# A change to a kernel

A Trainium2 kernel in raw Bass. Each change is traced through the code before it is run; then its result is given, and at the end why.

## The inputs

The reference program's inputs, by name, type and shape:

~~~text
x: float32 [8, 128, 256]
ctx_2048: float32 [8, 128, 256]
L0_attn_norm_w: float32 [256]
L0_attn_wq: float32 [2048, 256]
L0_attn_wk: float32 [2048, 256]
L0_attn_wv: float32 [2048, 256]
L0_attn_wo: float32 [256, 2048]
L0_attn_qA: float32 [16, 256]
L0_attn_qB: float32 [2048, 16]
L0_attn_kA: float32 [16, 256]
L0_attn_kB: float32 [2048, 16]
L0_attn_vA: float32 [16, 256]
L0_attn_vB: float32 [2048, 16]
L0_attn_oA: float32 [16, 2048]
L0_attn_oB: float32 [256, 16]
L0_xattn_time_decay: float32 [256]
L0_xattn_time_first: float32 [256]
L0_ffn_gate_cp: float32 [2033]
L0_ffn_up_cp: float32 [2033]
L0_ffn_down_cp: float32 [2033]
~~~

## The kernel

This version passes the check below. Parts that the changes do not touch are left out, as marked.

~~~python
from contextlib import ExitStack
import concourse.bass as bass
from concourse import mybir
F32 = mybir.dt.float32
F32R = mybir.dt.float32r
BF16 = mybir.dt.bfloat16
I32 = mybir.dt.int32
ALU = mybir.AluOpType
ACT = mybir.ActivationFunctionType
AX = mybir.AxisListType
P = 128
B, T, D = 8, 128, 256
H, DH = 16, 128
# ... lines 14 to 16 left out
PAIRS = H // 2
GROUPS = 2
GB = B // GROUPS
GT = GB * T
DC = D // P
UNITS = PAIRS * GROUPS * 2
# ... lines 23 to 28 left out
NO_STATE = -1e38
FORGET = -2e38
MASKED = -3e38
RING = 4
# ... lines 33 to 35 left out
BLK_LQK0, BLK_Q3, BLK_K3, BLK_V1, BLK_LQK1 = 13, 14, 15, 16, 18
# ... lines 37 to 45 left out
def block_at(p, k):
    if isinstance(p, int) and p == PAIRS - 1 and k > BLK_LQK0:
        k -= 1
    return FIRST_BLOCKS + PAIR_BLOCKS * p + k
def mid_at(p, k):
    return FIRST_MIDS + PAIR_MIDS * p + MID[k]
def bank_user_before(p, k):
    if k >= RING:
        return block_at(p, k - RING)
    if isinstance(p, int) and p == 0:
        return [0, 4, 5, 3][k]
    return block_at(p - 1, {0: BLK_V1, 1: BLK_V1 + 1, 2: BLK_LQK1, 3: BLK_K3}[k])
def wait_for(engine, sem, count):
    if isinstance(count, int) and count <= 0:
        return
    engine.wait_ge(sem, count)
def decoder_layer(nc, x, ctx_t, small, consts, lora_a, lora_b, w_qkv, w_o, knots, spline, piece, out):
    with ExitStack() as stack:
# ... lines 64 to 69 left out
        x_raw = sb("x_raw", [P, B, D])
# ... lines 71 to 75 left out
        sm = sb("sm", [P, 3, DC])
# ... lines 77 to 87 left out
        w_sum = sb("w_sum", [P, 2, 512])
# ... lines 89 to 109 left out
        coef_lo = sb("coef_lo", [96, 2, CHUNK], F32R)
        made = sb("made", [P, 3, CHUNK])
        fw = [[sb(f"fw{w}_{part}", [P, COLUMNS], F32R) for part in ("hi", "lo")] for w in range(3)]
        squares = sb("squares", [P, D])
        sum_sq = sb("sum_sq", [P, B])
        mean_sq = sb("mean_sq", [P, B])
        rms_inv = sb("rms_inv", [P, B])
        half = sb("half", [P, B])
        stats = sb("stats", [P, 2, GB, 6])
        mean_var = sb("mean_var", [P, 2, GB, 2])
        var_eps = sb("var_eps", [P, 2, GB])
        ln_inv = sb("ln_inv", [P, 2, GB])
# ... lines 122 to 129 stand in the diff
        y_t = [k_t[1], straight[0]]
        den_inv = straight[1]
        num = turned[0]
        den = turned[1]
        new_v = pt
        gated = [prob[0], prob[1]]
        th = [v_now[0][:, 0:2, :], v_now[0][:, 2:4, :]]
        ring = [ps(f"ring{n}") for n in range(RING)]
# ... lines 138 to 144 stand in the diff
        stored = sem("stored")
        squared, rms_step, rms_ready, x_normed = sem("squared"), sem("rms_step"), sem("rms_ready"), sem("x_normed")
        half_set = sem("half_set")
        small_cast, phi_cast = sem("small_cast"), sem("phi_cast")
        la_hi_ready, la_ready = sem("la_hi_ready"), sem("la_ready")
        blk_full, blk_mid, blk_free = sem("blk_full"), sem("blk_mid"), sem("blk_free")
        lb_hi_ready, lb_ready = sem("lb_hi_ready"), sem("lb_ready")
        w_hi_ready, w_ready = sem("w_hi_ready"), sem("w_ready")
        coef_made, coef_hi_ready, coef_ready = sem("coef_made"), sem("coef_hi_ready"), sem("coef_ready")
        piece_due = sem("piece_due")
        fw_hi_ready, fw_ready = sem("fw_hi_ready"), sem("fw_ready")
        turned_ready, q_ready, k_ready = sem("turned_ready"), sem("q_ready"), sem("k_ready")
# ... lines 157 to 164 left out
        exts_set = sem("exts_set")
        decay_exp = sem("decay_exp")
        x1t_full, k_copied = sem("x1t_full"), sem("k_copied")
        top_ready, peak_ready, aa_ready, bb_ready = sem("top_ready"), sem("peak_ready"), sem("aa_ready"), sem("bb_ready")
        e_old_arg, e_new_arg, keep_arg, add_k_arg = sem("e_old_arg"), sem("e_new_arg"), sem("keep_arg"), sem("add_k_arg")
# ... lines 170 to 175 left out
        x2t_full, x2t_hi, x2t_ready = sem("x2t_full"), sem("x2t_hi"), sem("x2t_ready")
# ... lines 177 to 189 left out
        def _(sp):
# ... lines 191 to 213 left out
            for g in range(GROUPS):
                sp.dma_start(x_raw[:, GB * g:GB * g + GB, :], x_view[:, GB * g:GB * g + GB, :]).then_inc(got_x, 16)
# ... lines 216 to 225 left out
            with sp.Fori(0, PAIRS - 1) as i:
                sp.wait_ge(blk_free, block_at(i, BLK_LV) + 1)
# ... lines 228 to 232 left out
                sp.wait_ge(blk_free, block_at(i, BLK_LWO) + 1)
                load_wo(i + 1)
                sp.wait_ge(blk_free, block_at(i, BLK_GEN + 2) + 1)
                load_piece(i + 1)
            out_view = out.rearrange("b t d -> t b d")
            for g in range(GROUPS):
                sp.wait_ge(ln_ready, GB * (4 + g + 1))
                sp.dma_start(out_view[:, GB * g:GB * g + GB, :], x_raw[:, GB * g:GB * g + GB, :]).then_inc(stored, 16)
            sp.wait_ge(stored, 16 * GROUPS)
        @block.tensor
        def _(pe):
# ... lines 244 to 248 left out
            def bank_for(p, k):
                wait_for(pe, blk_free, bank_user_before(p, k) + 1)
                return ring[k % RING]
# ... lines 252 to 272 left out
            def project(p, c, m):
                g, hh = c // 2, c % 2
                wait_for(pe, w_ready, 4 * p + 1 + hh)
# ... lines 276 to 281 left out
            def values(p, g):
                wait_for(pe, w_ready, 4 * p + 3)
                for j in range(2):
                    bank = bank_for(p, (BLK_V0, BLK_V1)[g] + j)
# ... lines 286 to 299 left out
            def scores(u, par):
# ... lines 301 to 303 left out
                pe.matmul(s_bank[:, :], ident_b[:, :], mask_b[:, :].unsqueeze(1).to_broadcast([P, GB, T]),
                          start=True, stop=False)
                for b in range(GB):
                    mm = pe.matmul(s_bank[:, T * b:T * b + T], q_t[par][:, b, :], k_t[par][:, b, :],
                                   start=False, stop=b == GB - 1)
                mm.then_inc(scores_ready, 1)
            def turn_probs(u, par):
                wait_for(pe, prob_ready, u + 1)
                wait_for(pe, ot_ready, u)
                for b in range(GB):
                    mm = pe.transpose(to_bank[:, T * b:T * b + T], prob[par][:, b, :], ident)
                mm.then_inc(pt_full, 1)
            def probs_v(u, p, c):
                g, hh = c // 2, c % 2
                wait_for(pe, pt_ready, u + 1)
                wait_for(pe, blk_free, block_at(p, (BLK_V0, BLK_V1)[g] + 1) + 1)
                for b in range(GB):
                    mm = pe.matmul(to_bank[:, T * b:T * b + T], v_now[g][:, b, DH * hh:DH * hh + DH], pt[:, b, :],
                                   start=True, stop=True)
                mm.then_inc(ot_full, 1)
            def out_project(u, p, c):
                g, hh = c // 2, c % 2
                wait_for(pe, ot_ready, u + 1)
                if hh == 0:
                    wait_for(pe, w_ready, 4 * p + 4)
# ... lines 329 to 334 left out
            def slot(s, p, c):
                static = isinstance(s, int)
                active = not static or s < UNITS
                if c == 3 and (not static or p + 1 < PAIRS):
# ... lines 339 to 349 left out
                if active:
# ... lines 351 to 358 left out
                    if c == 3:
                        values(p, 1)
                        if not static or p + 1 < PAIRS:
# ... lines 362 to 367 left out
            for n in range(4):
                dc, g = n // 2, n % 2
                for j in range(GB):
                    b = GB * g + j
                    wait_for(pe, x_normed, b + 1)
                    mm = pe.transpose(ring[n][:, T * j:T * j + T], acc[:, b, P * dc:P * dc + P], ident)
# ... lines 374 to 376 left out
            for hh in range(2):
                pe.wait_ge(blk_free, 2 + hh)
                for m in range(2):
                    for dc in range(DC):
                        n = 2 * m + dc
                        mm = pe.matmul(ring[1 + hh][:, P * n:P * n + P], la[:, m, P * dc:P * dc + P],
                                       lb[:, P * hh:P * hh + P], start=True, stop=True)
                mm.then_inc(blk_full, 1)
            pe.wait_ge(blk_free, 4)
            pe.wait_ge(small_cast, 2)
            pe.wait_ge(phi_cast, 1)
            for s in range(4):
                slot(s, 0, s)
            with pe.Fori(1, PAIRS - 1) as pair:
                for c in range(4):
                    slot(4 * pair + c, pair, c)
            for s in range(UNITS - 4, UNITS + 2):
# ... lines 394 to 403 stand in the diff
                                          x_raw[:, GB * g + j, P * c:P * c + P], ident)
                    mm.then_inc(x1t_full, 1)
            def y_to_tokens(g):
                wait_for(pe, y_ready, DC * (g + 1))
                if g == 0:
                    wait_for(pe, exp_ready, UNITS)
                    wait_for(pe, ot_ready, UNITS)
                for j, bank in enumerate((s_bank, to_bank)):
                    for n in range(2):
                        b = 2 * j + n
                        for c in range(DC):
                            mm = pe.transpose(bank[:, 256 * n + P * c:256 * n + P * c + P], y_t[c][:, b, :], ident)
                    mm.then_inc(y_full, 1)
            def x2_to_features(g):
                wait_for(pe, ln_ready, GB * (2 + g + 1))
                for c, bank in enumerate((s_bank, to_bank)):
                    for j in range(GB):
                        mm = pe.transpose(bank[:, T * j:T * j + T], x_raw[:, GB * g + j, P * c:P * c + P], ident)
                    mm.then_inc(x2t_full, 1)
            def down(g, ib):
                n = IB * g + ib
                wait_for(pe, inner_ready, n + 1)
                if ib == 0:
                    wait_for(pe, acc_added if g == 0 else down_added, 1 + 4 * PAIRS if g == 0 else 2 * g)
                for b in range(GB):
                    a = [part[:, b, :] for part in inner_parts[n % 2]]
                    mm = product(wo_bank[b // 2][:, 256 * (b % 2):256 * (b % 2) + 256], a,
                                 [fw[2][part][:, 256 * ib:256 * ib + 256] for part in range(2)],
                                 ib == 0 and b % 2 == 0, ib == IB - 1)
                mm.then_inc(down_full, 1)
            def ffn(g, after_block):
                cols = slice(GT * g, GT * g + GT)
                wait_for(pe, x2t_ready, DC * (g + 1))
                for ib in range(IB):
# ... lines 438 to 445 stand in the diff
                                         (xt_hi[:, hb, cols], xt_lo[:, hb, cols]), hb == 0, hb == DC - 1)
                        mm.then_inc(full, 1)
                    if ib > 1:
                        down(g, ib - 2)
                    if ib in after_block:
                        after_block[ib](1)
                down(g, IB - 2)
                down(g, IB - 1)
# ... lines 454 to 463 stand in the diff
            copy = nc.scalar.activation
            def halves(p, c, m):
                k = (BLK_Q, BLK_K)[m][c]
                s = 4 * p + c
                wait_for(act, blk_full, block_at(p, k) + 1)
                wait_for(act, (q_ready, k_ready)[m], s)
                bank = ring[k % RING]
                flat = turned[m][:, :, :].rearrange("p b t -> p (b t)")
                copy(flat[0:64, :], bank[64:128, :], ACT.Copy)
                copy(flat[64:128, :], bank[0:64, :], ACT.Copy).then_inc(blk_mid, 1)
            def high_weights(n_parity, dst, free):
                wait_for(act, blk_free, free)
                copy(dst, w_sum[:, n_parity, :], ACT.Copy).then_inc(w_hi_ready, 1)
            def lora_high(e):
                wait_for(act, got_lb, 48 * (e + 1))
                copy(lb[:, :], lb_raw[:, :], ACT.Copy).then_inc(lb_hi_ready, 1)
            def flat3(t):
                return t.rearrange("p a b -> p (a b)")
            def exponentials(u, par):
# ... lines 483 to 485 left out
                for b in range(GB):
                    ins = copy(prob[par][:, b, :], s_bank[:, T * b:T * b + T], ACT.Exp,
                               bias=neg_max[:, b:b + 1], scale=1.0, accum_out=row_sum[:, b:b + 1])
                ins.then_inc(exp_ready, 1)
            def first_piece(p, w):
                k = BLK_GEN + w
                wait_for(act, blk_full, block_at(p, k) + 1)
                wait_for(act, fw_ready, 3 * p - 2 + w)
                copy(made[:, w, :], ring[k % RING][:, 0:CHUNK], ACT.Copy).then_inc(blk_mid, 1)
            def high_spline(p, w):
                wait_for(act, blk_free, block_at(p, BLK_GEN + w) + 1)
                dst, src = weight_views(w, p, 0)
                copy(dst, src, ACT.Copy).then_inc(fw_hi_ready, 1)
            def high_out(u):
                wait_for(act, ot_full, u + 1)
                wait_for(act, wo_full, u)
                copy(flat3(ot_hi[:, :, :]), to_bank[:, :], ACT.Copy).then_inc(ot_hi_ready, 1)
            def slot(s, p, c):
# ... lines 504 to 507 left out
                if c == 3 and (not static or p + 1 < PAIRS):
                    wait_for(act, blk_full, block_at(p, BLK_LQK0) + 1)
                    high_weights(0, flat3(wqk[0][0][:, :, :]), block_at(p, BLK_LQK0) + 1)
                if not static or 0 <= s - 1 < UNITS:
                    exponentials(s - 1, (c + 1) % 2)
                if not static or 0 <= s - 2 < UNITS:
                    wait_for(act, pt_full, s - 1)
                    wait_for(act, ot_full, s - 2)
                    copy(flat3(pt[:, :, :]), to_bank[:, :], ACT.Copy).then_inc(pt_ready, 1)
                if active:
                    halves(p, c, 1)
                if active and c == 0:
                    wait_for(act, blk_full, block_at(p, BLK_LV) + 1)
                    high_weights(0, flat3(wv[0][:, :, :]), block_at(p, BLK_LV) + 1)
                if active and c == 1:
                    wait_for(act, blk_full, block_at(p, BLK_LV) + 1)
                    lora_high(p + 1)
                    wait_for(act, coef_made, p + 1)
                    if not static or p > 0:
                        wait_for(act, blk_full, block_at(p, BLK_GEN + 2) + 1 - PAIR_BLOCKS)
                    copy(flat3(coef_hi[:, :, :]), flat3(coef[:, :, :]), ACT.Copy).then_inc(coef_hi_ready, 1)
                if active and c == 2:
                    wait_for(act, blk_full, block_at(p, BLK_LWO) + 1)
                    wait_for(act, wo_full, 4 * p)
                    high_weights(1, flat3(wo[0][:, :, :]), block_at(p, BLK_LWO) + 1)
# ... lines 533 to 536 left out
                if c == 3 and (not static or p + 1 < PAIRS):
                    wait_for(act, blk_full, block_at(p, BLK_LQK1) + 1)
                    high_weights(1, flat3(wqk[1][0][:, :, :]), block_at(p, BLK_LQK1) + 1)
# ... lines 540 to 542 left out
            act.dma_start(sm[:, :, :], small).then_inc(got_small, 16)
            act.dma_start(cst[:, :, :], consts).then_inc(got_cst, 16)
            for b in range(B):
# ... lines 546 to 548 left out
                copy(squares[:, :], x_raw[:, b, :], ACT.Square, accum_out=sum_sq[:, b:b + 1]).then_inc(squared, 1)
            act.wait_ge(got_cst, 16)
            copy(phi[:, :, :], cst[:, 6:9, :], ACT.Copy).then_inc(phi_cast, 1)
            act.wait_ge(got_la, 48)
            copy(la[:, :, :], la_raw[:, :, :], ACT.Copy, scale=LORA_SCALE).then_inc(la_hi_ready, 1)
            lora_high(0)
            act.wait_ge(got_small, 16)
            for n in range(4):
                dc, g = n // 2, n % 2
                act.wait_ge(blk_full, n + 1)
                copy(xt_hi[:, dc, GT * g:GT * g + GT], ring[n][:, :], ACT.Copy, scale=sm[:, 0, dc:dc + 1]
                     ).then_inc(blk_mid, 1)
            copy(decay[:, :], sm[:, 1, :], ACT.Exp).then_inc(decay_exp, 1)
            for hh in range(2):
                act.wait_ge(blk_full, 5 + hh)
                high_weights(hh, flat3(wqk[hh][0][:, :, :]), 5 + hh)
            for s in range(4):
                slot(s, 0, s)
            with act.Fori(1, PAIRS - 1) as pair:
                for c in range(4):
                    slot(4 * pair + c, pair, c)
            for s in range(UNITS - 4, UNITS + 2):
                slot(s, s // 4, s % 4)
# ... lines 572 to 581 stand in the diff
                copy(buf, buf, ACT.Exp).then_inc(ready, 1)
            def exp_keep(n):
                exponential(n, keep[:, :, 1:], keep_arg, keep_ready)
            def exp_add_k(n):
                exponential(n, add_k[:, :, 1:], add_k_arg, add_k_ready)
            def exp_old(n):
                exponential(n, e_old[n % 2][:, :, :], e_old_arg, e_old_ready)
            def exp_new(n):
                exponential(n, e_new[n % 2][:, :, :], e_new_arg, e_new_ready)
            def x2_high(g):
                for c, bank in enumerate((s_bank, to_bank)):
                    wait_for(act, x2t_full, DC * g + c + 1)
                    copy(xt_hi[:, c, GT * g:GT * g + GT], bank[:, :], ACT.Copy).then_inc(x2t_hi, 1)
            def ffn(g, between):
                def high(n):
                    wait_for(act, up_used, n + 1)
                    wait_for(act, down_full, n - 1)
                    copy(flat3(inner_parts[n % 2][0][:, :, :]), flat3(gated[n % 2][:, :, :]), ACT.Copy
                         ).then_inc(inner_hi_ready, 1)
                for ib in range(IB):
                    n = IB * g + ib
                    wait_for(act, gate_full, n + 1)
                    wait_for(act, gate_used, n - 1)
                    copy(flat3(th[n % 2]), ring[2 * (n % 2)][:, :], ACT.Tanh, scale=0.5).then_inc(tanh_ready, 1)
                    if ib:
                        high(n - 1)
                    for step, chunk in between[ib]:
# ... lines 609 to 626 stand in the diff
        def _(dve):
            v = nc.vector
            def flat3(t):
                return t.rearrange("p a b -> p (a b)")
            def flat(t):
                return flat3(t[:, :, :])
            def low(dst, src, high):
                return v.tensor_tensor(dst, src, high.bitcast(F32), ALU.subtract)
            def cosine(p, c, m):
                k = (BLK_Q, BLK_K)[m][c]
                wait_for(dve, blk_mid, mid_at(p, k) + 1)
                wait_for(dve, (q_ready, k_ready)[m], 4 * p + c)
                v.tensor_tensor(straight[m][:, :, :], ring[k % RING][:, :].rearrange("p (b t) -> p b t", b=GB),
                                rope_cos[m].unsqueeze(1).to_broadcast([P, GB, T]), ALU.mult).then_inc(blk_free, 1)
            def sum_weights(n, parity, k, blk, raw, got, count):
                wait_for(dve, blk_full, blk + 1)
                wait_for(dve, got, count)
                wait_for(dve, w_ready, n - 1)
                v.tensor_tensor(w_sum[:, parity, :], ring[k % RING][:, :], raw, ALU.add).then_inc(blk_free, 1)
# ... lines 646 to 648 left out
            def add_rotated(u, p, c, m, ready):
                dst = (q_t, k_t)[m][c % 2]
                wait_for(dve, turned_ready, 2 * u + m + 1)
                wait_for(dve, blk_free, block_at(p, (BLK_Q, BLK_K)[m][c]) + 1)
                wait_for(dve, scores_ready, u - 1)
                v.tensor_tensor(dst[:, :, :], straight[m][:, :, :], turned[m][:, :, :], ALU.add).then_inc(ready, 1)
            def add_to_acc(u, p, g):
                wait_for(dve, wo_full, u + 1)
                wait_for(dve, acc_added, 1 + 4 * p)
                for j in range(2):
                    part = acc[:, GB * g + 2 * j:GB * g + 2 * j + 2, :]
                    v.tensor_tensor(flat3(part), wo_bank[j][:, :], flat3(part), ALU.add).then_inc(acc_added, 1)
            def new_values(p, g, j):
                k = (BLK_V0, BLK_V1)[g] + j
                wait_for(dve, blk_full, block_at(p, k) + 1)
                v.tensor_copy(flat3(v_now[g][:, 2 * j:2 * j + 2, :]), ring[k % RING][:, :]).then_inc(blk_free, 1)
            def second_piece(p, w):
# ... lines 666 to 669 left out
                v.copy_predicated(made[:, w, :], second[:, :], ring[k % RING][:, CHUNK:2 * CHUNK]
                                  ).then_inc(blk_free, 1)
# ... lines 672 to 675 left out
            def slot(s, p, c):
                static = isinstance(s, int)
                active = not static or s < UNITS
                if c == 3 and (not static or p + 1 < PAIRS):
                    sum_weights(4 * p + 4, 0, BLK_LQK0, block_at(p, BLK_LQK0), w_raw[:, 0, :], got_w, 16 * (p + 2))
                if active and c % 2 == 1 and (not static or s >= 4):
                    add_to_acc(s - 4, p - 1, c // 2)
                if not static or 0 <= s - 1 < UNITS:
                    wait_for(dve, scores_ready, s)
                    wait_for(dve, exp_ready, s - 1)
                    v.tensor_reduce(neg_max[:, :], s_bank[:, :].rearrange("p (b t) -> p b t", b=GB), AX.X, ALU.max,
# ... lines 687 to 697 left out
                if active:
# ... lines 699 to 701 left out
                    if c == 0:
                        sum_weights(4 * p + 2, 0, BLK_LV, block_at(p, BLK_LV), w_raw[:, 2, :], got_w, 16 * (p + 1))
                    if c in (1, 3):
                        new_values(p, c // 2, 1)
                    if c == 2:
                        sum_weights(4 * p + 3, 1, BLK_LWO, block_at(p, BLK_LWO), wo_raw[:, :], got_wo, 16 * (p + 1))
# ... lines 708 to 713 left out
                    if c == 3 and (not static or p + 1 < PAIRS):
                        sum_weights(4 * p + 5, 1, BLK_LQK1, block_at(p, BLK_LQK1), w_raw[:, 1, :], got_w, 16 * (p + 2))
                if static and s == UNITS:
                    dve.wait_ge(acc_added, 1 + 4 * (PAIRS - 1) + 2)
                    norm_stats(0, 0, acc)
                if not static or 0 <= s - 2 < UNITS:
                    wait_for(dve, ot_hi_ready, s - 1)
                    low(flat(ot_lo), to_bank[:, :], flat(ot_hi)).then_inc(ot_ready, 1)
# ... lines 722 to 724 left out
            def norm_stats(n, g, src):
                half_at = n % 2
                wait_for(dve, ln_ready, GB * (n - 1))
                for j in range(GB):
                    v.bn_stats(stats[:, half_at, j, :], src[:, GB * g + j, :]).then_inc(stats_step, 1)
                for j in range(GB):
                    wait_for(dve, stats_step, GB * n + j + 1)
                    v.bn_aggr(mean_var[:, half_at, j, :], stats[:, half_at, j, :]).then_inc(stats_ready, 1)
            def norm_apply(n, g, src):
                half_at = n % 2
                wait_for(dve, ln_inv_ready, n + 1)
                wait_for(dve, stats_ready, GB * n + GB)
                for j in range(GB):
                    b = GB * g + j
                    v.tensor_scalar(x_raw[:, b, :], src[:, b, :], mean_var[:, half_at, j, 0:1],
                                    ln_inv[:, half_at, j:j + 1], ALU.subtract, ALU.mult).then_inc(ln_ready, 1)
            dve.wait_ge(la_hi_ready, 1)
            v.scalar_tensor_tensor(la[64:96, :, :], la_raw[64:96, :, :], LORA_SCALE, la[64:96, :, :].bitcast(F32),
                                   ALU.mult, ALU.subtract).then_inc(la_ready, 1)
            lora_low(0)
            for b in range(B):
                wait_for(dve, rms_ready, 1)
                v.tensor_scalar(acc[:, b, :], x_raw[:, b, :], rms_inv[:, b:b + 1], None, ALU.mult).then_inc(x_normed, 1)
# ... lines 748 to 750 left out
            for n in range(4):
# ... lines 752 to 754 left out
                v.scalar_tensor_tensor(xt_lo[:, dc, cols], ring[n][:, :], sm[:, 0, dc:dc + 1],
                                       xt_hi[:, dc, cols].bitcast(F32), ALU.mult, ALU.subtract).then_inc(blk_free, 1)
# ... lines 757 to 759 left out
            v.tensor_scalar(acc[:, :, :], x_raw[:, :, :], 2.0, None, ALU.mult).then_inc(acc_added, 1)
            for s in range(4):
                slot(s, 0, s)
            with dve.Fori(1, PAIRS - 1) as pair:
                for c in range(4):
                    slot(4 * pair + c, pair, c)
            dve.wait_ge(decay_exp, 1)
            v.tensor_scalar(decay[:, :], decay[:, :], -1.0, None, ALU.mult).then_inc(tables_step, 1)
            for c in range(DC):
                v.memset(decay_tab[c][:, :, :], 0.0).then_inc(tables_step, 1)
            dve.wait_ge(tables_step, 1 + DC)
            for c in range(DC):
                v.tensor_scalar(decay_tab[c][:, :, :], decay_tab[c][:, :, :], decay[:, c:c + 1], None, ALU.add
                                ).then_inc(tables_step, 1)
# ... lines 774 to 780 stand in the diff
                slot(s, s // 4, s % 4)
            def scan_top(n):
                wait_for(dve, k_copied, n + 1)
# ... lines 784 to 804 stand in the diff
                wait_for(dve, top_ready, n + 1)
                wait_for(dve, aa_ready, n)
                wait_for(dve, bb_ready, n)
                v.scalar_tensor_tensor(keep[:, :, 1:], top[:, :, 0:T], decay[:, c:c + 1], top[:, :, 1:],
                                       ALU.add, ALU.subtract).then_inc(keep_arg, 1)
            def scan_bb(n):
                wait_for(dve, keep_ready, n + 1)
                wait_for(dve, add_k_ready, n + 1)
                wait_for(dve, den_old_ready, n)
                v.tensor_tensor_scan(flat(bb), flat(keep), flat(add_k), 0.0, ALU.mult, ALU.add).then_inc(bb_ready, 1)
            def scan_aa(n):
                wait_for(dve, keep_ready, n + 1)
                wait_for(dve, add_v_ready, n + 1)
                wait_for(dve, num_old_ready, n)
                v.tensor_tensor_scan(flat(aa), flat(keep), flat(add_v), 0.0, ALU.mult, ALU.add).then_inc(aa_ready, 1)
            def add_den(n):
                wait_for(dve, den_old_ready, n + 1)
                wait_for(dve, e_new_ready, n + 1)
                v.tensor_tensor(den[:, :, :], den[:, :, :], e_new[n % 2][:, :, :], ALU.add).then_inc(den_ready, 1)
            def invert_den(n):
# ... lines 825 to 827 left out
            def make_y(n):
# ... lines 829 to 833 left out
            def add_y(g):
                for j, bank in enumerate((s_bank, to_bank)):
                    part = flat3(x_raw[:, GB * g + 2 * j:GB * g + 2 * j + 2, :])
                    wait_for(dve, y_full, 2 * g + j + 1)
                    v.tensor_tensor(part, bank[:, :], part, ALU.add).then_inc(y_added, 1)
                dve.wait_ge(y_added, 2 * g + 2)
            def x2_low(g):
                for c, bank in enumerate((s_bank, to_bank)):
                    cols = slice(GT * g, GT * g + GT)
                    wait_for(dve, x2t_hi, DC * g + c + 1)
                    low(xt_lo[:, c, cols], bank[:, :], xt_hi[:, c, cols]).then_inc(x2t_ready, 1)
            def ffn(g, between):
                for ib in range(IB):
                    n = IB * g + ib
                    wait_for(dve, tanh_ready, n + 1)
                    wait_for(dve, inner_ready, n - 1)
                    v.scalar_tensor_tensor(flat(gated[n % 2]), flat3(th[n % 2]), 1.0, ring[2 * (n % 2)][:, :],
                                           ALU.add, ALU.mult).then_inc(gate_used, 1)
                    wait_for(dve, gate_used, n + 1)
                    wait_for(dve, up_full, n + 1)
                    v.tensor_tensor(flat(gated[n % 2]), ring[2 * (n % 2) + 1][:, :], flat(gated[n % 2]), ALU.mult
# ... lines 855 to 860 stand in the diff
                    part = flat3(x_raw[:, GB * g + 2 * j:GB * g + 2 * j + 2, :])
                    v.scalar_tensor_tensor(part, wo_bank[j][:, :], 0.5, part, ALU.mult, ALU.add
                                           ).then_inc(down_added, 1)
                dve.wait_ge(down_added, 2 * g + 2)
# ... lines 865 to 871 stand in the diff
            arg_new(0)
            arg_keep(0)
            slot(UNITS + 2, PAIRS, 2)
            scan_bb(0)
            scan_top(1)
            scan_aa(0)
            make_peak(1)
            arg_new(1)
            arg_keep(1)
            add_den(0)
            invert_den(0)
            scan_bb(1)
            scan_aa(1)
            add_den(1)
            make_y(0)
            invert_den(1)
            make_y(1)
# ... lines 889 to 904 stand in the diff
            norm_apply(4, 0, x_raw)
            ffn(1, [[]] * IB)
            add_down(1)
            norm_stats(5, 1, x_raw)
            norm_apply(5, 1, x_raw)
        @block.gpsimd
        def _(pool):
            gp = nc.gpsimd
            def flat3(t):
                return t.rearrange("p a b -> p (a b)")
            def sine(p, c, m):
                s = 4 * p + c
                wait_for(pool, blk_mid, mid_at(p, (BLK_Q, BLK_K)[m][c]) + 1)
                gp.tensor_tensor(turned[m][:, :, :], turned[m][:, :, :],
                                 rope_sin[m].unsqueeze(1).to_broadcast([P, GB, T]), ALU.mult).then_inc(turned_ready, 1)
            def low_weights(n, parity, dst, high):
                wait_for(pool, w_hi_ready, n + 1)
                gp.tensor_tensor(dst, w_sum[:, parity, :], high.bitcast(F32), ALU.subtract).then_inc(w_ready, 1)
            def slot(s, p, c):
                static = isinstance(s, int)
                active = not static or s < UNITS
                if active and c == 1:
# ... lines 927 to 929 left out
                    gp.tensor_tensor(coef[:, :, :], spline_tab[:, :, :],
# ... lines 931 to 936 left out
                if c == 3 and (not static or p + 1 < PAIRS):
                    low_weights(4 * p + 4, 0, flat3(wqk[0][1][:, :, :]), flat3(wqk[0][0][:, :, :]))
                if not static or 0 <= s - 1 < UNITS:
                    par = (c + 1) % 2
                    wait_for(pool, inv_ready, s)
                    gp.tensor_tensor(prob[par][:, :, :], prob[par][:, :, :],
# ... lines 943 to 948 left out
                if active and c == 1:
                    wait_for(pool, coef_hi_ready, p + 1)
                    gp.tensor_tensor(flat3(coef_lo[:, :, :]), flat3(coef[:, :, :]),
                                     flat3(coef_hi[:, :, :]).bitcast(F32), ALU.subtract).then_inc(coef_ready, 1)
                if active and c == 2:
                    low_weights(4 * p + 3, 1, flat3(wo[1][:, :, :]), flat3(wo[0][:, :, :]))
            gp.memset(half[:, :], -0.5).then_inc(half_set, 1)
            pool.wait_ge(squared, B)
            gp.tensor_scalar(mean_sq[:, :], sum_sq[:, :], 1.0 / D, RMS_EPS, ALU.mult, ALU.add).then_inc(rms_step, 1)
            pool.wait_ge(rms_step, 1)
            pool.wait_ge(half_set, 1)
            gp.tensor_tensor(rms_inv[:, :], mean_sq[:, :], half[:, :], ALU.pow).then_inc(rms_ready, 1)
# ... lines 961 to 965 left out
            with pool.Fori(1, PAIRS - 1) as pair:
# ... lines 967 to 970 left out
            def norm_inverse(n):
                half_at = n % 2
                wait_for(pool, stats_ready, GB * (n + 1))
                wait_for(pool, ln_ready, GB * (n - 1))
                gp.tensor_scalar(var_eps[:, half_at, :], mean_var[:, half_at, :, 1], LN_EPS, None, ALU.add
                                 ).then_inc(ln_step, 1)
                wait_for(pool, ln_step, n + 1)
                gp.tensor_tensor(ln_inv[:, half_at, :], var_eps[:, half_at, :], half[:, 0:GB], ALU.pow
                                 ).then_inc(ln_inv_ready, 1)
            def v_part(n):
                g, c = n // DC, n % DC
                return v_t[:, c, GT * g:GT * g + GT].rearrange("p (b t) -> p b t", b=GB)
            def arg_old(n):
                wait_for(pool, peak_ready, n + 1)
                wait_for(pool, den_old_ready, n - 1)
                wait_for(pool, num_old_ready, n - 1)
                gp.tensor_tensor(e_old[n % 2][:, :, :], top[:, :, 0:T], peak[n % 2][:, :, :], ALU.subtract
                                 ).then_inc(e_old_arg, 1)
            def arg_add_k(n):
# ... lines 990 to 996 stand in the diff
                gp.tensor_tensor(add_v[:, :, 1:], add_k[:, :, 1:], v_part(n), ALU.mult).then_inc(add_v_ready, 1)
            def old_den(n):
                wait_for(pool, bb_ready, n + 1)
                wait_for(pool, e_old_ready, n + 1)
                wait_for(pool, den_inv_ready, n)
                gp.tensor_tensor(den[:, :, :], e_old[n % 2][:, :, :], bb[:, :, 0:T], ALU.mult
                                 ).then_inc(den_old_ready, 1)
            def old_num(n):
                wait_for(pool, aa_ready, n + 1)
                wait_for(pool, e_old_ready, n + 1)
                wait_for(pool, y_ready, n)
                gp.tensor_tensor(num[:, :, :], e_old[n % 2][:, :, :], aa[:, :, 0:T], ALU.mult
                                 ).then_inc(num_old_ready, 1)
            def make_new_v(n):
                wait_for(pool, e_new_ready, n + 1)
                wait_for(pool, num_ready, n)
                gp.tensor_tensor(new_v[:, :, :], e_new[n % 2][:, :, :], v_part(n), ALU.mult).then_inc(new_v_ready, 1)
            def add_num(n):
                wait_for(pool, num_old_ready, n + 1)
                wait_for(pool, new_v_ready, n + 1)
                gp.tensor_tensor(num[:, :, :], num[:, :, :], new_v[:, :, :], ALU.add).then_inc(num_ready, 1)
            def ffn(g, between):
                for ib in range(IB):
                    n = IB * g + ib
                    for step, chunk in between[ib]:
                        step(chunk)
                    wait_for(pool, inner_hi_ready, n + 1)
                    hi, lo = inner_parts[n % 2]
                    gp.tensor_tensor(lo[:, :, :], gated[n % 2][:, :, :], hi[:, :, :].bitcast(F32), ALU.subtract
                                     ).then_inc(inner_ready, 1)
            pool.wait_ge(got_v, 16)
            norm_inverse(0)
            arg_old(0)
            arg_add_k(0)
            make_add_v(0)
            old_den(0)
            arg_old(1)
            arg_add_k(1)
            old_num(0)
            make_add_v(1)
            make_new_v(0)
            add_num(0)
            old_den(1)
            old_num(1)
            make_new_v(1)
# ... lines 1042 to 1051 stand in the diff
def spline_tables():
    import numpy as np
    knots_n = max(16, int(INTER * D / 128.9))
    t = np.linspace(0.0, knots_n - 1.0, D * INTER, dtype=np.float64)
    interval = np.clip(np.floor(t).astype(np.int64), 0, knots_n - 2).reshape(COLUMNS, P)
    j = np.arange(COLUMNS)
    base = 127 * (j // P) + j % P - 2
    first = interval[:, 0]
    second = (interval != first[:, None]).T.astype(np.int32)
    catmull = 0.5 * np.array([[0, -1, 2, -1], [2, 0, -5, 3], [0, 1, 4, -3], [0, 0, -1, 1]], np.float64)
    table = np.zeros((32, 2, COLUMNS))
    for side in (0, 1):
# ... lines 1064 to 1070 left out
        for k in range(4):
# ... lines 1072 to 1074 left out
            for r in range(5):
                np.add.at(table[:, side], (np.where(ok, kk * 5 + r, 31), j), np.where(ok, co[min(r, 3)], 0))
# ... lines 1077 to 1099 left out
def lay_out(inputs):
# ... lines 1101 to 1112 left out
    lora_b = np.zeros((PAIRS + 1, 32, 3, 2 * DH), f)
    by_pair = lambda m: m.reshape(RANK, PAIRS, 2 * DH).transpose(1, 0, 2)
    lora_b[:PAIRS, 0:16, 0], lora_b[:PAIRS, 16:32, 0] = by_pair(a["qB"].T), by_pair(a["kB"].T)
    lora_b[:PAIRS, 0:16, 1] = by_pair(a["vB"].T)
    lora_b[1:, 0:16, 2] = by_pair(a["oA"])
    arrays["lora_b"] = lora_b.reshape(PAIRS + 1, 32, 3 * 2 * DH)
    w_qkv = np.zeros((PAIRS, P, 3, 512), f)
    q = a["wq"].reshape(PAIRS, 2, DH, DC, P).transpose(0, 4, 1, 3, 2)
    k = a["wk"].reshape(PAIRS, 2, DH, DC, P).transpose(0, 4, 1, 3, 2)
    w_qkv[:, :, 0:2, 0:256] = q.reshape(PAIRS, P, 2, 256)
    w_qkv[:, :, 0:2, 256:512] = k.reshape(PAIRS, P, 2, 256)
    v = a["wv"].reshape(PAIRS, 2 * DH, DC, P).transpose(0, 3, 2, 1)
    w_qkv[:, :, 2] = v.reshape(PAIRS, P, 512)
    arrays["w_qkv"] = w_qkv.reshape(PAIRS, P, 3 * 512)
    arrays["w_o"] = np.ascontiguousarray(
        a["wo"].reshape(D, PAIRS, 2, DH).transpose(1, 3, 2, 0)).reshape(PAIRS, DH, 512)
# ... lines 1129 to 1134 left out
    arrays["knots"] = np.ascontiguousarray(
        knots.reshape(96, PAIRS, CHUNK).transpose(1, 0, 2))
    arrays["spline"] = np.ascontiguousarray(
        table.reshape(32, 2, PAIRS, CHUNK).transpose(2, 0, 1, 3)).reshape(PAIRS, 32, 2 * CHUNK)
    arrays["piece"] = np.ascontiguousarray(second.reshape(P, PAIRS, CHUNK).transpose(1, 0, 2))
# ... lines 1140 to 1155 left out
~~~

## The check

Each version is built for the chip and then run in the instruction-level simulator with its race detector on. The run must end, and the outputs must be finite and agree with the reference within bounds. A version can fail by a data race, a semaphore race, a deadlock, NaN or inf, wrong values, a read of memory that it has not written, or a refusal by the build. The simulator fills memory that was never written with NaN and refuses most reads of bytes that still belong to an earlier tile.

## Change 1, to the kernel above

~~~diff
--- before.py
+++ after.py
@@ -122,8 +122,10 @@
         decay = sb("decay", [P, DC])
         decay_tab = [sb(f"decay_tab{c}", [P, GB, T + 1]) for c in range(DC)]
         scan_bufs = sb("scan_bufs", [P, 7, GB * (T + 1)])
-        k_ext, top, keep, add_k, add_v, aa, bb = [
+        k_first, top, keep, add_k, add_v, aa, bb = [
             scan_bufs[:, n, :].rearrange("p (b t) -> p b t", b=GB) for n in range(7)]
+        k_second = w_sum[:, :, :].rearrange("p a n -> p (a n)")[:, 0:GB * (T + 1)].rearrange("p (b t) -> p b t", b=GB)
+        k_ext = [k_first, k_second]
         la_raw = scan_bufs[0:96, 0:2, :].rearrange("p a n -> p (a n)")[:, 0:4 * D].rearrange("p (k n) -> p k n", k=4)
         raw_part = [w_raw[:, n, :].rearrange("p (b t) -> p b t", b=GB) for n in range(3)]
         peak, e_old, e_new = [q_t[0], raw_part[0]], [q_t[1], raw_part[1]], [k_t[0], raw_part[2]]
@@ -138,7 +140,7 @@
         s_bank = ps("s_bank")
         to_bank = ps("to_bank")
         wo_bank = [ps(f"wo_bank{n}") for n in range(2)]
-        x1_bank = [[ring[0], ring[1]], [s_bank, to_bank]]
+        x1_bank = [[ring[0], ring[1]], [ring[2], ring[3]]]
         got_x, got_small, got_cst, got_la = sem("got_x"), sem("got_small"), sem("got_cst"), sem("got_la")
         got_lb, got_w, got_wo = sem("got_lb"), sem("got_w"), sem("got_wo")
         got_knots, got_tab, got_second, got_v = sem("got_knots"), sem("got_tab"), sem("got_second"), sem("got_v")
@@ -394,10 +396,7 @@
                 slot(s, s // 4, s % 4)
             def x1_to_channels(g):
                 wait_for(pe, ln_ready, GB * (g + 1))
-                if g == 0:
-                    wait_for(pe, blk_free, block_at(PAIRS - 1, BLK_V1 + 1) + 1)
-                else:
-                    wait_for(pe, x2t_ready, DC)
+                wait_for(pe, blk_free, block_at(PAIRS - 1, BLK_V1 + 1) + 1)
                 for c in range(DC):
                     for j in range(GB):
                         mm = pe.transpose(x1_bank[g][c][:, T * j:T * j + T],
@@ -438,8 +437,8 @@
                     n = IB * g + ib
                     for w, full, used in ((0, gate_full, gate_used), (1, up_full, up_used)):
                         wait_for(pe, used, n - 1)
-                        if n == 0:
-                            wait_for(pe, k_copied, DC)
+                        if n < 2:
+                            wait_for(pe, k_copied, DC * (n + 1))
                         for hb in range(DC):
                             at = 256 * ib + P * hb
                             mm = product(ring[2 * (n % 2) + w][:, :], [fw[w][part][:, at:at + P] for part in range(2)],
@@ -454,10 +453,10 @@
             x1_to_channels(0)
             slot(UNITS + 2, PAIRS, 2)
             y_to_tokens(0)
+            x1_to_channels(1)
             x2_to_features(0)
             wait_for(pe, fw_ready, 3 * PAIRS)
-            ffn(0, {0: x1_to_channels, 6: y_to_tokens})
-            x2_to_features(1)
+            ffn(0, {5: y_to_tokens, 7: x2_to_features})
             ffn(1, {})
         @block.scalar
         def _(act):
@@ -572,10 +571,10 @@
             def copy_k(n):
                 g, c = n // DC, n % DC
                 wait_for(act, x1t_full, n + 1)
-                wait_for(act, exts_set, 4)
-                wait_for(act, e_new_arg, n)
-                wait_for(act, add_k_arg, n)
-                copy(k_ext[:, :, 1:], x1_bank[g][c][:, :].rearrange("p (b t) -> p b t", b=GB), ACT.Copy
+                wait_for(act, exts_set, 5)
+                wait_for(act, e_new_arg, n - 1)
+                wait_for(act, add_k_arg, n - 1)
+                copy(k_ext[n % 2][:, :, 1:], x1_bank[g][c][:, :].rearrange("p (b t) -> p b t", b=GB), ACT.Copy
                      ).then_inc(k_copied, 1)
             def exponential(n, buf, argument, ready):
                 wait_for(act, argument, n + 1)
@@ -609,18 +608,20 @@
                         step(chunk)
                 high(IB * g + IB - 1)
             copy_k(0)
+            copy_k(1)
             exp_old(0)
             exp_keep(0)
             exp_add_k(0)
             exp_new(0)
-            copy_k(1)
             exp_old(1)
             exp_keep(1)
             exp_add_k(1)
             exp_new(1)
+            copy_k(2)
+            copy_k(3)
             x2_high(0)
-            ffn(0, [[], [(copy_k, 2)], [(exp_keep, 2), (exp_add_k, 2), (exp_old, 2), (exp_new, 2), (copy_k, 3)], [],
-                    [(exp_keep, 3), (exp_old, 3), (exp_new, 3)], [(exp_add_k, 3)], [], []])
+            ffn(0, [[(exp_keep, 2), (exp_add_k, 2), (exp_old, 2), (exp_new, 2)], [],
+                    [(exp_keep, 3), (exp_old, 3), (exp_new, 3)], [(exp_add_k, 3)], [], [], [], []])
             x2_high(1)
             ffn(1, [[]] * IB)
         @block.vector
@@ -774,7 +775,9 @@
             dve.wait_ge(tables_step, 1 + 2 * DC)
             for c in range(DC):
                 v.memset(decay_tab[c][:, :, 0:1], FORGET).then_inc(tables_step, 1)
-            v.memset(k_ext[:, :, 0:1], NO_STATE).then_inc(exts_set, 1)
+            dve.wait_ge(w_ready, 4 * PAIRS)
+            for t in k_ext:
+                v.memset(t[:, :, 0:1], NO_STATE).then_inc(exts_set, 1)
             for t in (keep, add_k, add_v):
                 v.memset(t[:, :, 0:1], 0.0).then_inc(exts_set, 1)
             for s in range(UNITS - 4, UNITS + 1):
@@ -784,21 +787,21 @@
                 wait_for(dve, keep_arg, n)
                 wait_for(dve, e_old_arg, n)
                 wait_for(dve, add_k_arg, n)
-                v.tensor_tensor_scan(flat(top), flat(decay_tab[n % DC]), flat(k_ext), NO_STATE, ALU.add, ALU.max
+                v.tensor_tensor_scan(flat(top), flat(decay_tab[n % DC]), flat(k_ext[n % 2]), NO_STATE, ALU.add, ALU.max
                                      ).then_inc(top_ready, 1)
             def make_peak(n):
                 c = n % DC
                 wait_for(dve, top_ready, n + 1)
                 wait_for(dve, e_old_arg, n - 1)
                 wait_for(dve, e_new_arg, n - 1)
-                v.scalar_tensor_tensor(peak[n % 2][:, :, :], k_ext[:, :, 1:], sm[:, 2, c:c + 1], top[:, :, 0:T],
+                v.scalar_tensor_tensor(peak[n % 2][:, :, :], k_ext[n % 2][:, :, 1:], sm[:, 2, c:c + 1], top[:, :, 0:T],
                                        ALU.add, ALU.max).then_inc(peak_ready, 1)
             def arg_new(n):
                 c = n % DC
                 wait_for(dve, peak_ready, n + 1)
                 wait_for(dve, new_v_ready, n - 1)
                 wait_for(dve, den_ready, n - 1)
-                v.scalar_tensor_tensor(e_new[n % 2][:, :, :], k_ext[:, :, 1:], sm[:, 2, c:c + 1],
+                v.scalar_tensor_tensor(e_new[n % 2][:, :, :], k_ext[n % 2][:, :, 1:], sm[:, 2, c:c + 1],
                                        peak[n % 2][:, :, :], ALU.add, ALU.subtract).then_inc(e_new_arg, 1)
             def arg_keep(n):
                 c = n % DC
@@ -855,6 +858,10 @@
                                     ).then_inc(up_used, 1)
                     for step, chunk in between[ib]:
                         step(chunk)
+            def second_stats(g):
+                norm_stats(2 + g, g, x_raw)
+            def second_apply(g):
+                norm_apply(2 + g, g, x_raw)
             def add_down(g):
                 wait_for(dve, down_full, IB * (g + 1))
                 for j in range(2):
@@ -865,7 +872,7 @@
             norm_apply(0, 0, acc)
             slot(UNITS + 1, PAIRS, 1)
             dve.wait_ge(tables_step, 1 + 3 * DC)
-            dve.wait_ge(exts_set, 4)
+            dve.wait_ge(exts_set, 5)
             dve.wait_ge(got_v, 16)
             scan_top(0)
             make_peak(0)
@@ -889,16 +896,18 @@
             dve.wait_ge(acc_added, 1 + 4 * PAIRS)
             norm_stats(1, 1, acc)
             add_y(0)
-            norm_stats(2, 0, x_raw)
+            second_stats(0)
             norm_apply(1, 1, acc)
-            norm_apply(2, 0, x_raw)
+            second_apply(0)
             x2_low(0)
-            ffn(0, [[], [(scan_top, 2), (make_peak, 2), (arg_new, 2), (arg_keep, 2)], [(scan_bb, 2), (scan_top, 3)],
-                    [(scan_aa, 2), (make_peak, 3), (arg_new, 3), (arg_keep, 3)], [(add_den, 2), (invert_den, 2)],
-                    [(make_y, 2), (scan_bb, 3), (scan_aa, 3)], [(add_den, 3), (invert_den, 3), (make_y, 3)], []])
-            add_y(1)
-            norm_stats(3, 1, x_raw)
-            norm_apply(3, 1, x_raw)
+            scan_top(2)
+            make_peak(2)
+            arg_new(2)
+            arg_keep(2)
+            ffn(0, [[(scan_bb, 2), (scan_top, 3)], [(scan_aa, 2), (make_peak, 3), (arg_new, 3), (arg_keep, 3)],
+                    [(add_den, 2), (invert_den, 2)], [(make_y, 2), (scan_bb, 3), (scan_aa, 3)],
+                    [(add_den, 3), (invert_den, 3)], [(make_y, 3)], [(add_y, 1), (second_stats, 1)],
+                    [(second_apply, 1)]])
             x2_low(1)
             add_down(0)
             norm_stats(4, 0, x_raw)
@@ -990,7 +999,7 @@
                 wait_for(pool, top_ready, n + 1)
                 wait_for(pool, add_v_ready, n)
                 wait_for(pool, bb_ready, n)
-                gp.tensor_tensor(add_k[:, :, 1:], k_ext[:, :, 1:], top[:, :, 1:], ALU.subtract).then_inc(add_k_arg, 1)
+                gp.tensor_tensor(add_k[:, :, 1:], k_ext[n % 2][:, :, 1:], top[:, :, 1:], ALU.subtract).then_inc(add_k_arg, 1)
             def make_add_v(n):
                 wait_for(pool, add_k_ready, n + 1)
                 wait_for(pool, aa_ready, n)
@@ -1042,10 +1051,11 @@
             add_num(1)
             norm_inverse(1)
             norm_inverse(2)
-            ffn(0, [[], [(arg_old, 2), (arg_add_k, 2)], [(make_add_v, 2), (old_den, 2)], [(old_num, 2), (arg_old, 3)],
+            arg_old(2)
+            arg_add_k(2)
+            ffn(0, [[(make_add_v, 2), (old_den, 2)], [(old_num, 2), (arg_old, 3)],
                     [(make_new_v, 2), (add_num, 2), (arg_add_k, 3)], [(make_add_v, 3), (old_den, 3)],
-                    [(old_num, 3), (make_new_v, 3), (add_num, 3)], []])
-            norm_inverse(3)
+                    [(old_num, 3), (make_new_v, 3), (add_num, 3)], [], [], [(norm_inverse, 3)]])
             norm_inverse(4)
             ffn(1, [[]] * IB)
             norm_inverse(5)
~~~

### Trace

1. The hunks in order.
- `k_ext` becomes a pair: `k_first` in `scan_bufs`, `k_second` over the first 516 floats of `w_sum`.
- `x1_bank[1]` moves from `s_bank, to_bank` to `ring[2], ring[3]`.
- `x1_to_channels` waits on `blk_free` for both groups; the `x2t_ready` wait goes.
- PE `ffn`: waits `k_copied >= 2` at n=0, `>= 4` at n=1.
- PE order: `x1_to_channels(1)` before `x2_to_features(0)`; `y_to_tokens(1)` after ib 5, `x2_to_features(1)` after ib 7.
- ACT `copy_k`: `exts_set` 5, `e_new_arg` and `add_k_arg` at n-1, target `k_ext[n % 2]`.
- ACT order: `copy_k(1)` earlier, `copy_k(2)` and `copy_k(3)` before `x2_high(0)`; the `between` list shifts.
- DVE: new `dve.wait_ge(w_ready, 4 * PAIRS)`, two `k_ext` memsets, both before the loop over slots 28 to 32.
- DVE `scan_top`, `make_peak`, `arg_new` index `k_ext[n % 2]`; helper names; `exts_set` 5; chunks 2 and 3 and the group-1 norm move.
- Pool `arg_add_k` indexes `k_ext[n % 2]`; chunk steps and `norm_inverse(3)` move.

2. Constants. PAIRS=8, GB=4, DC=2, UNITS=32, so `4 * PAIRS` is 32. `k_second` takes 4*129=516 of the 1024 floats of `w_sum` per partition: parity 0 columns 0..511 and parity 1 columns 0..3. It is in bounds, in SBUF, fp32, and allocates nothing. The memset writes flat elements 0, 129, 258, 387, all in parity 0.

3. How `w_ready` counts. The printed increment is Pool's `low_weights(n, ...)`: `wait_for(pool, w_hi_ready, n + 1)`, then `.then_inc(w_ready, 1)`. The PE waits fix the numbering: `4 * p + 1 + hh` for q/k weights, `4 * p + 3` in `values`, `4 * p + 4` in `out_project`. So weight set n brings the count to n+1. Set 4p+2 is wv, set 4p+3 is wo, sets 4p+4 and 4p+5 are made at c == 3 only when `p + 1 < PAIRS`. The last set is n=31, the wo of pair 7, and it brings `w_ready` to 32. This agrees with the passing wait `4 * p + 4` = 32 at p=7: the final value equals the new wait's count.

4. Who makes set 31. Pool, in `slot` with `active and c == 2`: `low_weights(4 * p + 3, 1, ...)`, which at p=7 waits `w_hi_ready >= 32`. ACT gives that in its slot 30: `high_weights(1, flat3(wo[0][:, :, :]), block_at(p, BLK_LWO) + 1)`, which first does `wait_for(act, blk_free, free)` and copies `w_sum[:, 1, :]`. That `blk_free` count and the `w_sum` data come from DVE: `if c == 2: sum_weights(4 * p + 3, 1, BLK_LWO, block_at(p, BLK_LWO), wo_raw[:, :], ...)`, ending in `.then_inc(blk_free, 1)`. For p=7 this is DVE's `slot(30, 7, 2)`.

5. Where DVE stands at the new wait. Its stream runs `for s in range(4)` (pair 0), then `dve.Fori(1, PAIRS - 1)` (pairs 1..6, slots 4..27), then the decay tables, then the new `dve.wait_ge(w_ready, 4 * PAIRS)`, then the memsets, and only then `for s in range(UNITS - 4, UNITS + 1): slot(s, s // 4, s % 4)`, slots 28..32. Is slot 30 ahead of the wait? It is not: the diff's context shows the loop header after the `keep, add_k, add_v` memsets.

6. The highest value `w_ready` can reach. By slot 27 (p=6, c=3) DVE has issued `sum_weights` for n=28 and n=29. Sets 30 (slot 28, c == 0) and 31 (slot 30) are not issued. ACT's `high_weights` for set 30 waits `blk_free >= block_at(7, BLK_LV) + 1`. Every printed `blk_free` increment is DVE's (`cosine`, `sum_weights`, `new_values`, `second_piece`, the first `xt_lo` loop), and this count includes DVE's `sum_weights` in slot 28. So `w_hi_ready` stops at 30 and `w_ready` at 30. The Trainium skill, PSUM — Partial Sum Buffer, states that the VectorE queue is strict FIFO, so slot 28 cannot pass the wait. The cycle: DVE waits `w_ready >= 32`, Pool waits `w_hi_ready >= 31`, ACT waits `max_ready` from DVE. PE stalls on `pt_ready >= 27` in `probs_v`. No schedule breaks it.

7. Could left-out lines supply the two missing counts? Pool lines 943 to 948, 961 to 965 and 967 to 970 are left out, the wv `low_weights` call presumably among the first. The printed wo call for set 31 alone needs `w_hi_ready >= 32`, and the passing `out_project` wait ties count 32 to that call, so the finding rests on printed lines.

8. Anything failing before the stall? Everything ahead of the wait on all engines is unchanged code. The `k_second` memset lies behind the wait and never runs, so it cannot race with `sum_weights` on `w_sum`. For the build: views by `rearrange` and slicing of `w_sum` keep dim 0 as the partition; `copy` from `ring[2]` on ACT and transposes into it are legal engine/memory pairs; Pool reads `k_ext` in SBUF only. No new semaphore or buffer appears.

9. The places beyond the stall, briefly.
- `exts_set`: two plus three memsets give 5, matching both waits.
- `ring[2]`, `ring[3]` in `x1_to_channels(1)`: pair 7 has no LQK1 block, so `block_at(7, BLK_V1 + 1) + 1` covers the last ring block. PE n=0 writes `ring[0..1]` after `k_copied >= 2`; n=1 writes `ring[2..3]` after `k_copied >= 4`, which orders them behind `copy_k(2)` and `copy_k(3)`.
- `copy_k(3)` overwrites `k_second` after `e_new_arg >= 2` and `add_k_arg >= 2`; `arg_new(1)` itself waits `peak_ready >= 2`, and `make_peak(1)` waits `top_ready >= 2`, so all readers of chunk 1 are done.
- `copy_k(2)` waits `x1t_full >= 3`, which needs `ln_ready >= 8` from `norm_apply(1, 1, acc)`; that sits before `x2_low(0)` on DVE and needs nothing from later ACT work.
- `x2_to_features(1)` after ib 7 waits `ln_ready >= 16` from `second_apply(1)`, run after DVE's n=7 gate work, which PE has already fed. `ln_inv_ready >= 4` comes from Pool's `norm_inverse(3)` before its ib 7 step. ACT `high(7)` needs `down_full >= 6`, given by `down(0, 5)` ahead of the hook. It overwrites no `xt_hi` columns of group 0.
These show no second fault, and none of them is reached.

10. Weighing. The one fault found is certain on every schedule and comes before any new access executes: DVE waits for `w_ready` 32 while the `sum_weights` calls that lead to counts 31 and 32 stand later in its own stream. The run is expected to stop with `w_ready` at 30, DVE at the new wait and Pool, ACT and PE stalled behind it, as a deadlock.

Verdict before the run: it deadlocks (chance of passing: 2 in 100).

### Result

The version deadlocked.

~~~text
DeadlockException: Deadlock detected!
simulate(): machine quiescent with 13 timeline(s) still parked — deadlock:
  Core 0: DVE waits for PL, PL waits for DVE.
  The program has branches, so an instruction said to be still to come may never run.
  Core 0: DVE is stuck at I-2653 (Memset, kernel.py:780): w_ready (Sem127) is 30 and must be >= 32. PL I-3303 (TensorTensor, kernel.py:931) would add 1, but comes 2 instructions after I-3299, where PL is stuck; 1 more instruction would add to it.
  Core 0: PL is stuck at I-3299 (TensorTensor, kernel.py:951): inv_ready (Sem140) is 27 and must be >= 28. DVE I-2666 (Reciprocal, kernel.py:694) would add 1, but comes 10 instructions after I-2653, where DVE is stuck; 4 more instructions woul
~~~

## Trying a fix

Steps 5 and 6 found it: DVE is parked at the w_ready wait, 30 against 32. The cut message parks PL at inv_ready, 27 against 28, rather than at step 6's w_hi_ready; DVE's Reciprocal behind the wait would supply it. The k_second wait and memset belong after slot 32.

~~~diff
--- before.py
+++ after.py
@@ -776,11 +776,11 @@
             for c in range(DC):
                 v.memset(decay_tab[c][:, :, 0:1], FORGET).then_inc(tables_step, 1)
-            dve.wait_ge(w_ready, 4 * PAIRS)
-            for t in k_ext:
-                v.memset(t[:, :, 0:1], NO_STATE).then_inc(exts_set, 1)
+            v.memset(k_first[:, :, 0:1], NO_STATE).then_inc(exts_set, 1)
             for t in (keep, add_k, add_v):
                 v.memset(t[:, :, 0:1], 0.0).then_inc(exts_set, 1)
             for s in range(UNITS - 4, UNITS + 1):
                 slot(s, s // 4, s % 4)
+            dve.wait_ge(w_ready, 4 * PAIRS)
+            v.memset(k_second[:, :, 0:1], NO_STATE).then_inc(exts_set, 1)
             def scan_top(n):
                 wait_for(dve, k_copied, n + 1)
~~~

After slot 32 DVE has issued all sum_weights calls, so ACT and Pool can finish set 31 and w_ready reaches 32. That count orders the k_second memset behind every w_sum reader. exts_set still totals 5, before copy_k and scan_top need it. The remaining risk is the never-executed part of the change: the chunk and norm steps moved in ffn, and a possible left-out alias of w_sum. The printed waits close both orderings that could be recounted. Chance of passing: 85 in 100.

The patched version passed the check.

The run confirms that DVE gets past the moved wait, and that the moved `ffn` chunk steps, which the failing run never reached, pass as well; it was not run on a chip. The patch cures the fault and keeps both `k_ext` buffers and the new order. It gives up only the early `k_second` memset, which must stay behind the last use of the parity-0 half of `w_sum`, by set 30. No left-out alias of `w_sum` showed in the run.

## Why change 1 failed

The deciding rule: on an in-order queue, a wait cannot depend on that queue's later instructions. The Trainium skill, PSUM — Partial Sum Buffer, states that the VectorE queue is strict FIFO; the rest comes from the code. Before the change `k_ext` lay in `scan_bufs`, so its early memset needed no `w_ready` wait. A chip would hang too (not run): the Trainium skill, Debugging Trainium Hangs, lists unsatisfiable semaphore waits as a cause.

The trace in hindsight. Steps 5 and 6 decided it: the wait for 32 precedes slots 28 and 30 in DVE's stream, and `w_ready` stops at 30, as the message confirms.

Step 6 is false in the link "Pool waits `w_hi_ready >= 31`". Pool stops earlier, at the `inv_ready` wait of its slot 28, which hangs on DVE directly, so the reported cycle holds DVE and Pool without ACT. The stall points that step 6 gave ACT and PE rest partly on left-out lines, and the printed message does not name them.

Step 7's doubt is settled: the message leaves two increments pending. It places the first on Pool's stream behind its stall, and the printed call for set 31 stands later still, in Pool's slot 30. So no left-out line supplies the missing counts in time. Step 9 named no second fault, and the run of the patched version showed none.

Step 2 puts the end of `k_second` in parity 1, columns 0..3. The memset itself touches only parity 0, whose last reader is set 30, so for the memset alone the count 31 would do. `copy_k(1)`, which waits for `exts_set`, also writes those parity 1 columns, and set 31 reads them; the wait for 32 in the patched version covers both.

To carry over. When a semaphore wait is added to an engine's stream, follow the increments that it still needs back to their inputs and check that none needs an instruction standing later in that same stream. Setup code placed between a loop and its peeled last trips runs before those trips.
